# A change to a kernel

A Trainium2 kernel in raw Bass. Each change is traced through the code before it is run; then its result is given, and at the end why.

## The inputs

From the reference program:

~~~python
kernel_name = 'mk_gnn_preln_d2_gnn_r32_9a9099'
~~~

The reference program's inputs, by name, type and shape:

~~~text
x: float32 [50000, 128]
src: int32 [100000]
dst: int32 [100000]
edge_attr_64: float32 [1650000, 64]
L0_gnn_Wl1: float32 [128, 128]
L0_gnn_bl1: float32 [128]
L0_gnn_Wr1: float32 [128, 128]
L0_gnn_Wlh: float32 [2, 128, 128]
L0_gnn_blh: float32 [2, 128]
L0_gnn_Wrh: float32 [2, 128, 128]
L1_gnn_W: float32 [128, 128]
L1_gnn_att_src: float32 [128]
L1_gnn_att_dst: float32 [128]
L1_gnn_bias: float32 [128]
L1_gnn_We: float32 [64, 128]
L1_gnn_be: float32 [128]
~~~

## The kernel

This version passes the check below. Parts that the changes do not touch are left out, as marked.

~~~python
import concourse.bass as bass
from concourse import mybir
from contextlib import ExitStack
F32 = mybir.dt.float32
BF16 = mybir.dt.bfloat16
I32 = mybir.dt.int32
ALU = mybir.AluOpType
ACT = mybir.ActivationFunctionType
AX = mybir.AxisListType
P = 128
N = 50000
E = 100000
D = 128
TILE = 2 * P
NG = -(-N // TILE)
NPAD = NG * TILE
TAIL = N - (NG - 1) * TILE
BEYOND = 1 << 20
NW = 3
SG = 4
NSG = NG // SG
SW = 2 * SG + 1
NWIN = NSG * SW
CH = 5
# ... lines 25 to 35 stand in the diff
NAT_P, NAT = 125, 800
CW = 132
FAR = float(1 << 18)
NOWHERE = -1000.0
BIG = 2.0 ** 126
CUT = 2.0 ** 100
LAYERS = 3
EP = (E // (RUN + 1) + 2) * (RUN + 1)
class Step:
    def __init__(self, i, off):
        if i is not None and off < 0:
            i, off = i - 1, off + UNROLL
        self.i, self.off = i, off
        self.t = off if i is None else UNROLL * i + off
# ... lines 50 to 55 stand in the diff
        own = off // SG * SW + 2 * self.k
        self.w = own if i is None else WRING * i + own
        self.win = [(own + n) % WRING for n in range(NW)]
        self.new = range(0 if self.k == 0 else 1, NW)
    def at(self, d):
        return Step(self.i, self.off + d)
    def uses(self, ring):
        return self.off // ring if self.i is None else (UNROLL // ring) * self.i + self.off // ring
def steps(eng, late, body):
    for t in range(UNROLL):
        body(Step(None, t))
    with eng.Fori(1, NG // UNROLL) as i:
        for off in range(UNROLL):
            body(Step(i, off))
    for t in range(NG // UNROLL * UNROLL, NG + late):
        body(Step(None, t))
def ahead(s, d):
    return [s.at(k) for k in range(d + 1)] if s.i is None and s.t == 0 else [s.at(d)]
def in_phase(q):
    return NG // DEEP + (q < NG % DEEP)
def gathered(q):
    return NW if q % SG == 0 else NW - 1
def columns(n):
    return (P, P + P) if n == 0 else (0, P) if n == SW - 1 else (0, TILE)
def wait(eng, sem, value):
    if not isinstance(value, int) or value > 0:
        eng.wait_ge(sem, value)
class Count:
    def __init__(self, sem):
        self.sem, self.base, self.per, self.i, self.n = sem, 0, 0, 0, 0
    def begin(self, per, i):
        self.per, self.i, self.n = per, i, 0
    def inc(self, instruction, by=1):
# ... lines 89 to 92 left out
    def at(self, n):
        return self.i * self.per + (self.base + n)
# ... lines 95 to 97 left out
def build(nc, x, src, dst, wl1, bl1, wr1, wlh, blh, wrh, w_gat, att_s, att_d, bias, out):
    ctx = ExitStack()
    with ctx:
        def sb(name, shape, dt=F32):
            return ctx.enter_context(nc.sbuf_tensor(name, shape, dt))
# ... lines 103 to 109 left out
        x1_d = nc.dram_tensor("x1_d", [NPAD, D], F32).ap()
        ident = sb("ident", [P, P])
# ... lines 112 to 115 left out
        iota_b = sb("iota_b", [P, TILE], BF16)
# ... lines 117 to 160 left out
        flag = sb("flag", [1, 1], I32)
        place = sb("place", [P, NG, CH])
        vals = sb("vals", [P, NG, CH, 4], BF16)
        cmask = sb("cmask", [P, 2, CH, TILE], BF16)
        placed = sb("placed", [P, NWIN, 4])
# ... lines 166 to 186 stand in the diff
        mv = sb("mv", [P, 2, 2, 2])
        std = sb("std", [P, 2, 2])
# ... lines 189 to 213 stand in the diff
        g_dst = sb("g_dst", [P, CW])
        g_sum = sb("g_sum", [P, CW])
# ... lines 216 to 223 left out
        w_idx = sb("w_idx", [P, 1], I32)
# ... lines 225 to 232 left out
        bank = [ctx.enter_context(nc.psum_tensor(f"bank{i}", [P, 512], F32)) for i in range(8)]
        ps_agg = [bank[0], bank[1]]
# ... lines 235 to 244 stand in the diff
                 "wt_ps wt_cp first_ps idx_g cm_done pl_ps pl_cp prep_end "
# ... lines 246 to 254 stand in the diff
        S = {n: sem(n) for n in names}
        row_ld = [sem(f"row_ld{q}") for q in range(DEEP)]
        def rows_there(eng, g, ph):
            eng.wait_ge(row_ld[g.q], 16 * gathered(g.q) * ((ph - 1) * in_phase(g.q) + g.uses(DEEP) + 1))
        block = ctx.enter_context(nc.Block())
        def tab_rows(t, p):
            return tab[p][bass.ds(t * (2 * TILE), 2 * TILE), :].rearrange("(j p r) d -> p j (r d)", j=2, r=2)
        def node_rows(a, t):
            return a[bass.ds(t * TILE, TILE), :].rearrange("(j p) d -> p j d", j=2)
        def sync_program(eng):
# ... lines 265 to 281 left out
            for to in edges:
                eng.dma_start(to[E:EP].rearrange("(p a) -> p a", p=2), pad[:, :]).then_inc(S["edge_st"], 16)
# ... lines 284 to 287 left out
            eng.wait_ge(S["flag_rdy"], 1)
# ... lines 289 to 293 left out
        def fast_sync(eng):
            def load_x(s):
# ... lines 296 to 298 left out
                else:
                    eng.dma_start(xin[:, s.r, :, :], node_rows(x, s.t)).then_inc(ld, 16)
            def store(o, ph):
                eng.wait_ge(S["g_cp"], ph * NG + o.t + 1)
                eng.wait_ge(S["u_cp"], ph * NG + o.t + 1)
                eng.dma_start(tab_rows(o.t, ph % 2), gu[:, o.r, :, :]).then_inc(S[f"st{o.r}"], 16)
            def phase0(s):
                for g in ahead(s, 2):
                    if g.there:
                        wait(eng, S["h_a"], g.t - RING + 1)
# ... lines 309 to 313 left out
            for ph in range(1, LAYERS + 1):
                ka = (ph - 1) * NG
                for r in range(RING):
                    eng.wait_ge(S[f"st{r}"], 16 * (ph * NG // RING))
                def load(g):
                    wait(eng, S["h_v"], ka + g.t - RING + 1)
                    eng.dma_start(own[:, g.r, :, :], tab_rows(g.t, (ph - 1) % 2)).then_inc(S[f"own_ld{g.r}"], 16)
                    if ph == LAYERS:
                        wait(eng, S["x1_v"], g.t - RING + 1)
                        load_x(g)
                def phase(s):
# ... lines 325 to 329 left out
                    if ph == LAYERS and s.at(-1).there:
                        o = s.at(-1)
                        eng.wait_ge(S["x1b_v"], o.t + 1)
                        eng.dma_start(node_rows(x1_d, o.t), x1b[:, o.b, :, :]).then_inc(S[f"stx{o.b}"], 16)
                    if ph == LAYERS and s.at(-5).there:
                        o = s.at(-5)
                        eng.wait_ge(S["g_cp"], ph * NG + o.t + 1)
                        eng.dma_start(node_rows(tab_c, o.t), gu[:, o.r, :, 0:CW]).then_inc(S[f"st{o.r}"], 16)
                if ph == LAYERS:
                    eng.wait_ge(S["h_a"], NG)
                    eng.wait_ge(S["one_v"], 1)
                steps(eng, 5 if ph == LAYERS else 3, phase)
            for r in range(RING):
                eng.wait_ge(S[f"st{r}"], 16 * ((LAYERS + 1) * NG // RING))
# ... lines 344 to 362 stand in the diff
            g = S["const_g"]
            eng.memset(ident[:, :], 0.0).then_inc(g, 1)
            eng.iota(iota_i[:, :], pattern=[[1, RUN]], base=0, channel_multiplier=0).then_inc(g, 1)
            eng.iota(part_i[:, :], pattern=[[P, 2]], base=0, channel_multiplier=1).then_inc(g, 1)
            eng.memset(xin[:, :, :, :], 0.0).then_inc(g, 1)
            eng.wait_ge(g, 1)
            eng.affine_select(out=ident[:, :], in_=ident[:, :], compare_op=ALU.not_equal, fill=1.0,
                              base=0, pattern=[[-1, P]], channel_multiplier=1).then_inc(g, 1)
            eng.memset(shift_m[:, :], 0.0).then_inc(S["shift_g"], 1)
            eng.wait_ge(S["shift_g"], 1)
            eng.affine_select(out=shift_m[:, :], in_=shift_m[:, :], compare_op=ALU.not_equal, fill=1.0,
                              base=1, pattern=[[-1, HALF]], channel_multiplier=1).then_inc(S["shift_g"], 1)
            eng.memset(rows[:, :, :], 0.0).then_inc(S["zrow"], 1)
# ... lines 376 to 384 left out
            eng.affine_select(out=low[:, :], in_=low[:, :], compare_op=ALU.is_ge, fill=1.0,
                              base=0, pattern=[[1, P]], channel_multiplier=-1).then_inc(S["low_g"], 1)
# ... lines 387 to 389 left out
            for q in range(2):
                eng.indirect_dma_start(out=row_d[:, q, :], out_offset=None,
                                       in_=dst.rearrange("(p a) -> p a", a=NAT),
                                       in_offset=bass.IndirectOffsetOnAxis(ap=row_i[:, q:q + 1], axis=0)
                                       ).then_inc(S["row_ld"], 16)
# ... lines 395 to 397 left out
            for q in range(2):
                for a, to in zip(view, (run_s, run_d)):
                    eng.indirect_dma_start(out=to[:, q, :], out_offset=None, in_=a,
                                           in_offset=bass.IndirectOffsetOnAxis(ap=start_i[:, q:q + 1], axis=1)
                                           ).then_inc(S["run_ld"], 16)
            eng.wait_ge(S["flag_rdy"], 1)
# ... lines 404 to 408 left out
        def fast_gpsimd(eng):
            eng.wait_ge(S["zrow"], 2)
            for ph in range(1, LAYERS + 2):
                ka = (ph - 1) * NG
                for r in range(RING):
                    eng.wait_ge(S[f"st{r}"], 16 * (ph * NG // RING))
                table = tab[(ph - 1) % 2] if ph <= LAYERS else tab_c
                width = D if ph <= LAYERS else CW
                last = 2 * NPAD - 1 if ph <= LAYERS else NPAD - 1
# ... lines 418 to 424 stand in the diff
                        wait(eng, S["pv_done"], s.t - DEEP + 2)
                    if s.i is not None:
# ... lines 427 to 433 stand in the diff
                    eng.wait_ge(S["agg_done"], LAYERS * NG)
                steps(eng, 0, gathers)
        def scalar_program(eng):
            for n in range(7):
                eng.wait_ge(S["wt_ps"], n + 1)
                to = wcat[:, n // 2, (n % 2) * D:(n % 2 + 1) * D] if n < 6 else w_t[:, :]
                eng.activation(to, bank[n][:, 0:P], ACT.Copy).then_inc(S["wt_cp"], 1)
            eng.activation(wg[:, 0:D], w_raw[:, 6, :], ACT.Copy).then_inc(S["wt_cp"], 1)
            eng.wait_ge(S["wt_ps"], 8)
            eng.activation(wg[:, D:D + 2], bank[0][:, 0:2], ACT.Copy).then_inc(S["wg_cp"], 1)
            for q in range(2):
                for k in range(4):
# ... lines 446 to 448 left out
                    to = place[:, :, :].rearrange("p (t u) c -> p t u c", u=2)[:, :, q, :] if k == 0 else \
                        vals[:, :, :, k - 1].rearrange("p (t u) c -> p t u c", u=2)[:, :, q, :]
                    eng.activation(to, view, ACT.Copy).then_inc(S["pl_cp"], 1)
            eng.wait_ge(S["flag_rdy"], 1)
# ... lines 453 to 457 left out
        def fast_scalar(eng):
            def norm_scale(g, k):
                eng.wait_ge(S["ln_v"], k + 1)
                eng.activation(std[:, g.b, :], mv[:, g.b, :, 1], ACT.Sqrt, bias=eps[:, 0:1]).then_inc(S["ln_a"], 1)
            def norm(g, k, kb, tile, at):
                eng.wait_ge(S["nmr_v"], k + 1)
                wait(eng, S["tr_done"], kb + g.t - 1)
                for j in range(2):
                    a = eng.activation(h[:, g.b, j * D:(j + 1) * D], tile[:, at, j, :], ACT.Relu,
                                       bias=nmr[:, g.b, j:j + 1], scale=rstd[:, g.b, j:j + 1])
                a.then_inc(S["h_a"], 1)
            def ht_copy(g, kb):
                eng.wait_ge(S["tr_done"], kb + g.t + 1)
                wait(eng, S["dense_done"], kb + g.t - 1)
                eng.activation(h_t[:, g.b, :], ps_t[g.b][:, 0:2 * P], ACT.Copy).then_inc(S["ht_cp"], 1)
            def g_copy(g, kb, width=D):
                eng.wait_ge(S["dense_done"], kb + g.t + 1)
                wait(eng, S[f"st{g.r}"], 16 * (kb // RING + g.uses(RING)))
                eng.activation(gu[:, g.r, :, 0:width], pair(ps_g[g.b], width, TILE), ACT.Copy).then_inc(S["g_cp"], 1)
            def phase0(s):
# ... lines 478 to 483 left out
                if s.at(-4).there:
                    g_copy(s.at(-4), 0)
# ... lines 486 to 498 stand in the diff
                kb = ph * NG
                def phase(s):
                    if ph == LAYERS and s.at(-2).there:
                        norm(s.at(-2), NG + s.t - 2, kb, x1, s.b)
                    if ph == LAYERS and s.at(-3).there:
                        ht_copy(s.at(-3), kb)
                    o = s.at(-3 if ph < LAYERS else -5)
# ... lines 506 to 512 stand in the diff
                    if ph == LAYERS and s.at(-1).there:
                        norm_scale(s.at(-1), NG + s.t - 1)
# ... lines 515 to 546 stand in the diff
            for n in range(7):
                eng.transpose(bank[n][:, 0:P], w_raw[:, n, :], ident[:, :]).then_inc(S["wt_ps"], 1)
# ... lines 549 to 551 left out
            eng.transpose(bank[7][:, 0:NAT_P], first[:, :], ident[0:NAT_P, 0:NAT_P]).then_inc(S["first_ps"], 1)
# ... lines 553 to 557 left out
            for q in range(2):
                for k in range(4):
# ... lines 560 to 563 left out
                    for c in range(CH):
                        m = eng.transpose(bank[n % 4 + 2][:, c * HALF:(c + 1) * HALF],
                                          qty[:, k, c * P:(c + 1) * P], ident[0:HALF, 0:HALF])
                    m.then_inc(S["prep_p"], 1)
            eng.wait_ge(S["flag_v"], 1)
            eng.matmul(bank[1][0:1, 0:8], ones[:, 0:1], stat[:, :], start=True, stop=True).then_inc(S["flag_ps"], 1)
            eng.wait_ge(S["flag_rdy"], 1)
# ... lines 571 to 575 left out
        def fast_tensor(eng):
            eng.wait_ge(S["pl_cp"], 8)
# ... lines 578 to 585 stand in the diff
                    for c in cs:
                        a = (w - BAND[c]) * P
                        m = eng.matmul(to[:, at:at + 3], cmask[:, s.b, c, a:a + P],
                                       vals[:, bass.ds(s.t, 1), c, 0:3].rearrange("p t v -> p (t v)"),
                                       start=(c == cs[0] and (w > 0 or s.k == 0)),
                                       stop=(c == cs[-1] and (w < NW - 1 or s.k == SG - 1)))
                m.then_inc(S["pl_ps"], 1)
            def turn_h(g, kb, ready, n):
                eng.wait_ge(ready, n)
                wait(eng, S["ht_cp"], kb + g.t - 1)
                for j in range(2):
                    m = eng.transpose(ps_t[g.b][:, j * P:(j + 1) * P], h[:, g.b, j * D:(j + 1) * D], ident[:, :])
                m.then_inc(S["tr_done"], 1)
            def dense(g, kb, w_g, w_u, width):
                eng.wait_ge(S["ht_cp"], kb + g.t + 1)
                wait(eng, S["g_cp"], kb + g.t - 1)
                if w_u is not None:
                    wait(eng, S["u_cp"], kb + g.t - 1)
# ... lines 604 to 618 left out
            for ph in range(1, LAYERS + 1):
                kb = ph * NG
                ka = (ph - 1) * NG
                def phase(s):
                    if s.there:
                        eng.wait_ge(S["mask_done"], ka + s.t + 1)
                        wait(eng, S["z_v"], ka + s.t - 1)
                        rows_there(eng, s, ph)
                        for w, j, m0 in ((0, 0, 0), (1, 0, 1), (1, 1, 2), (2, 1, 3)):
                            c0 = P * (1 - m0 % 2)
# ... lines 629 to 631 left out
                            if m0 == 1:
                                eng.wait_ge(S[f"own_ld{s.r}"], 16 * (ka // RING + s.uses(RING) + 1))
                            if m0 % 2:
                                m = eng.matmul(ps_agg[s.b][:, j * TILE:j * TILE + D], ident[:, :],
                                               own[:, s.r, j, 0:D], start=False, stop=True)
                        m.then_inc(S["agg_done"], 1)
                    if ph < LAYERS:
                        if s.at(-1).there:
                            turn_h(s.at(-1), kb, S["h_v"], ka + s.t)
# ... lines 641 to 645 left out
                        if s.at(-4).there:
                            dense(s.at(-4), kb, wg[:, :], None, D + 2)
# ... lines 648 to 689 stand in the diff
            eng.memset(ones[:, :], 1.0).then_inc(S["const_v"], 1)
            eng.memset(eps[:, :], 1e-5).then_inc(S["const_v"], 1)
# ... lines 692 to 697 left out
                eng.wait_ge(S["prep_seq"], seq[0])
            op(eng.tensor_copy(iota[:, :], iota_i[:, :]))
# ... lines 700 to 707 stand in the diff
            op(eng.tensor_scalar(even[:, :], odd_i[:, :], -1.0, 1.0, ALU.mult, ALU.add))
            op(eng.memset(zero4[:, :], 0.0))
            op(eng.memset(lead[:, :], 0.0))
            eng.wait_ge(S["zrow"], 1)
            eng.memset(rows[:, :, D:D + 1], 1.0).then_inc(S["zrow"], 1)
# ... lines 713 to 717 left out
            op(eng.tensor_reduce(stat[0:NAT_P, 0:1], cmp_n[:, :], AX.X, ALU.add))
# ... lines 719 to 731 left out
            eng.wait_ge(S["row_ld"], 32)
# ... lines 733 to 793 left out
            eng.sem_inc(S["flag_v"], 1)
            eng.wait_ge(S["flag_ps"], 1)
# ... lines 796 to 806 left out
            eng.sem_inc(S["flag_rdy"], 1)
# ... lines 808 to 813 left out
        def fast_vector(eng, op):
# ... lines 815 to 834 left out
            def scale(g, k):
# ... lines 836 to 848 left out
            def phase0(s):
                if s.there:
                    eng.wait_ge(S[f"x_ld{s.r}"], 16 * (s.uses(RING) + 1))
# ... lines 852 to 862 left out
            eng.wait_ge(S["prep_end"], NSG)
# ... lines 864 to 871 left out
            def masks(g, to, io, done, w, value):
                if w not in g.new:
                    return
                a, b = columns(2 * g.k + w)
                node = dcol[:, bass.ds(g.w + w, 1)]
                if value is None:
                    m = eng.tensor_scalar(to[:, g.win[w] % MRING, a:b], io[:, a:b], node, None, ALU.is_equal)
                else:
                    m = eng.tensor_scalar(to[:, g.win[w], a:b], io[:, a:b], node, value, ALU.not_equal, ALU.mult)
                if w == NW - 1:
                    m.then_inc(S[done], 1)
            for ph in range(1, LAYERS + 1):
                ka = (ph - 1) * NG
                kb = ph * NG
                if ph == LAYERS:
                    for r in range(RING):
                        eng.wait_ge(S[f"st{r}"], 16 * (ph * NG // RING))
                    eng.memset(gu[:, :, :, D + 2:CW], 1.0).then_inc(S["one_v"], 1)
                def phase(s):
                    def mask_part(w):
                        g = s.at(1)
                        if g.there:
                            if w == 0:
                                wait(eng, S["agg_done"], ka + g.t - 1)
# ... lines 896 to 907 left out
                    if s.there:
                        mask_part(0)
                        inv_t = inv[:, bass.ds(s.t, 1), :].rearrange("p t j -> p (t j)")
                        if ph == 1:
                            eng.wait_ge(S["cnt_v"], k + 1)
                            eng.reciprocal(inv_t, cnt[:, :]).then_inc(S["inv_v"], 1)
# ... lines 914 to 917 left out
                        wait(eng, S["h_v"], k)
# ... lines 919 to 925 left out
                    if s.there:
                        if ph < LAYERS:
                            to = h[:, s.b, :].rearrange("p (j d) -> p j d", j=2)
                            eng.wait_ge(S["tr_done"], kb + s.t - 1)
                        else:
                            to = act[:, :, :]
# ... lines 932 to 936 left out
                    if ph == LAYERS:
                        if s.there:
                            eng.wait_ge(S["h_v"], k + 1)
                            eng.wait_ge(S[f"x_ld{s.r}"], 16 * (NG // RING + s.uses(RING) + 1))
                            wait(eng, S["h_a"], NG + s.t - 1)
                            eng.tensor_tensor(x1[:, s.b, :, :], act[:, :, :], xin[:, s.r, :, :], ALU.add
                                              ).then_inc(S["x1_v"], 1)
                        o = s.at(-1)
                        if o.there:
                            scale(o, NG + o.t)
                            wait(eng, S[f"stx{o.b}"], 16 * o.uses(2))
                            eng.tensor_tensor(x1b[:, o.b, :, :], x1[:, o.b, :, :],
                                              b_bc[:, LAYERS, :].unsqueeze(1).to_broadcast([P, 2, D]), ALU.add
                                              ).then_inc(S["x1b_v"], 1)
# ... lines 951 to 1023 stand in the diff
            return rows_ if w is None else rows_[:, 0:w]
        def node_loop(eng, body):
# ... lines 1026 to 1066 left out
        def general_gpsimd(eng):
            stored = {0: 32, 1: 32, 2: 32, 3: 48}
            v_base = 0
            for ph in range(LAYERS + 1):
# ... lines 1071 to 1075 left out
                with eng.Fori(0, NE) as i:
# ... lines 1077 to 1083 left out
                    eng.sem_inc(S["turn"], 1)
                    for to, frm, c in ((g_row, table, 0), (g_sum, gen_s, 1), (g_dst, table, 1))[:k]:
                        rw.inc(eng.indirect_dma_start(out=to[:, :], out_offset=None, in_=frm,
                                                      in_offset=bass.IndirectOffsetOnAxis(ap=se[:, c:c + 1], axis=0),
                                                      bounds_check=N - 1, oob_is_err=False), 16)
                    eng.wait_ge(S["ge_v"], i * v_n + (v_base + v_n))
                    eng.sem_inc(S["turn"], 1)
# ... lines 1091 to 1095 left out
                    eng.sem_inc(S["turn"], 1)
# ... lines 1097 to 1099 left out
        def general_scalar(eng):
            v_base = m_base = 0
            for ph in range(LAYERS + 2):
                vn = NODE_V[ph]
                mn = NODE_M[ph]
                if ph == LAYERS + 1:
                    with eng.Fori(0, NE) as i:
                        eng.wait_ge(S["ge_v"], i * 18 + (8 * NE * LAYERS + 16))
                        eng.activation(g1[:, 6:7], g1[:, 5:6], ACT.Exp).then_inc(S["ge_a"], 1)
# ... lines 1109 to 1111 left out
                        eng.activation(wide[:, :], bank[2][:, 0:P], ACT.Copy).then_inc(S["ge_a"], 1)
# ... lines 1113 to 1185 left out
        def general_vector(eng):
# ... lines 1187 to 1242 left out
            for ph in range(LAYERS + 2):
# ... lines 1244 to 1251 left out
                def body(t, n):
# ... lines 1253 to 1269 left out
                    elif ph <= LAYERS:
# ... lines 1271 to 1275 left out
                        to = g_node[:, 0:D] if ph < LAYERS else wide[:, :]
# ... lines 1277 to 1324 left out
~~~

## The check

Each version is built for the chip and then run in the instruction-level simulator with its race detector on. The run must end, and the outputs must be finite and agree with the reference within bounds. A version can fail by a data race, a semaphore race, a deadlock, NaN or inf, wrong values, a read of memory that it has not written, or a refusal by the build. The simulator fills memory that was never written with NaN and refuses most reads of bytes that still belong to an earlier tile.

## Change 1, to the kernel above

~~~diff
--- before.py
+++ after.py
@@ -25,11 +25,13 @@
 RUN = CH * P
 BAND = [0, 0, 1, 1, 1]
 HALF = NG // 2
-UNROLL = 8
+UNROLL = 12
 WRING = UNROLL // SG * SW
-MRING = 6
+MRING = SW
 RING = 4
-DEEP = 8
+DEEP = 12
+GRING = UNROLL // SG
+NRING = 6
 NT = -(-N // P)
 NE = -(-E // P)
 TAIL_T = N - (NT - 1) * P
@@ -50,6 +52,8 @@
         self.b = off % 2
         self.r = off % RING
         self.q = off % DEEP
+        self.n = off % NRING
+        self.g = off // SG % GRING
         self.there = i is not None or 0 <= off < NG
         self.last = i is None and off == NG - 1
         self.k = off % SG
@@ -166,21 +170,22 @@
         idx = sb("idx", [P, NWIN], I32)
         dcol = sb("dcol", [P, NWIN])
         empty = sb("empty", [P, NWIN])
-        ibuf = sb("ibuf", [P, DEEP, NW], I32)
+        ibuf = sb("ibuf", [P, GRING, SW], I32)
         rows = sb("rows", [P, WRING, CW])
-        own = sb("own", [P, RING, 2, 2 * D])
+        sage = sb("sage", [P, 26 * D * 2])
+        own = sage[:, 0:2048].rearrange("p (r j d) -> p r j d", r=RING, j=2)
         xin = sb("xin", [P, RING, 2, D])
         mask = sb("mask", [P, MRING, TILE])
-        h = sb("h", [P, 2, 2 * D])
-        h_t = sb("h_t", [P, 2, 2 * P])
-        gu = sb("gu", [P, RING, 2, 2 * D])
+        gu = sage[:, 2048:4096].rearrange("p (r j d) -> p r j d", r=RING, j=2)
+        h = sage[:, 4096:4608].rearrange("p (b d) -> p b d", b=2)
+        h_t = sage[:, 4608:5120].rearrange("p (b d) -> p b d", b=2)
+        act = sage[:, 5120:5376].rearrange("p (j d) -> p j d", j=2)
+        zed = sage[:, 5376:5632].rearrange("p (j d) -> p j d", j=2)
+        x1 = sage[:, 5632:6144].rearrange("p (b j d) -> p b j d", b=2, j=2)
+        x1b = sage[:, 6144:6656].rearrange("p (b j d) -> p b j d", b=2, j=2)
         early = gu[0:HALF, :, :, :].rearrange("p r j d -> p (r j d)")
         w_hi = early[:, 0:RUN]
         w_d = early[:, RUN:3 * RUN].rearrange("p (q e) -> p q e", q=2)
-        act = sb("act", [P, 2, D])
-        zed = sb("zed", [P, 2, D])
-        x1 = sb("x1", [P, 2, 2, D])
-        x1b = sb("x1b", [P, 2, 2, D])
         cnt = sb("cnt", [P, 2])
         inv = sb("inv", [P, NG, 2])
         bst = sb("bst", [P, 2, 6])
@@ -189,25 +194,29 @@
         rstd = sb("rstd", [P, 2, 2])
         nmr = sb("nmr", [P, 2, 2])
         own_c = sb("own_c", [P, DEEP, 2, CW])
-        x1c = sb("x1c", [P, DEEP, 2, D])
         cut = sb("cut", [P, WRING, TILE], BF16)
-        ident_b = sb("ident_b", [P, P], BF16)
-        ident_2 = sb("ident_2", [P, P])
-        node_of = sb("node_of", [P, 2, 4 * P])
-        mx = sb("mx", [P, 2])
-        top = sb("top", [P, 2])
-        zs = sb("zs", [P, 2, 2])
-        adm = sb("adm", [P, 2, 3, 2])
-        dself = sb("dself", [P, 2, 2])
-        pself = sb("pself", [P, 2, 2])
-        own_p = sb("own_p", [P, 2, 2, D + 3])
-        ez = sb("ez", [P, NW])
-        el = sb("el", [P, NW])
-        ed = sb("ed", [P, 2, NW])
-        prob = sb("prob", [P, 2, 4 * P])
+        prob = sage[:, 0:2304].rearrange("p (w n) -> p w n", w=SW)
+        node_of = sage[:, 2304:3840].bitcast(BF16).rearrange("p (r e) -> p r e", r=NRING)
+        x1c = sage[:, 3840:5376].rearrange("p (r j d) -> p r j d", r=NRING, j=2)
+        res = sage[:, 5376:5888].rearrange("p (b j d) -> p b j d", b=2, j=2)
+        part_o = sage[:, 5888:6144].rearrange("p (j d) -> p j d", j=2)
+        score = mask
+        mx = sb("mx", [P, 2 * SG])
+        top = sb("top", [P, 2 * SG])
+        zs = sb("zs", [P, 2, 2 * SG])
+        lead_s = sb("lead_s", [P, 2 * SG])
+        adm = sb("adm", [P, 2 * SG, 2])
+        adm_r = sb("adm_r", [P, 2 * SG, 2])
+        adm_b = sb("adm_b", [P, 2 * SG, 2, 3], BF16)
+        dself = sb("dself", [P, 2 * SG])
+        pself = sb("pself", [P, 2 * SG])
+        pself_2 = sb("pself_2", [P, GRING, 2 * SG])
+        edge_v = sb("edge_v", [P, SW, 2])
+        ez = sb("ez", [P, SW])
+        el = sb("el", [P, SW])
+        ed = sb("ed", [P, GRING, SW])
         dsum = sb("dsum", [P, 2])
         rden = sb("rden", [P, 2])
-        res = sb("res", [P, 2, 2, D])
         low = sb("low", [P, P])
         se = sb("se", [P, 2], I32)
         g_row = sb("g_row", [P, CW])
@@ -235,10 +244,10 @@
         ps_t = [bank[2], bank[3]]
         ps_g = [bank[4], bank[5]]
         ps_u = [bank[6], bank[7]]
-        ps_place = [bank[0], bank[1]]
+        ps_place = [bank[0], bank[1], bank[0]]
         ps_z = [bank[0], bank[1]]
-        ps_e = [bank[4], bank[5]]
-        ps_o = [bank[6], bank[7]]
+        ps_e = bank[2]
+        ps_o = bank[4:8]
         def pair(bk, w=D, stride=D):
             return bk[:, 0:2 * stride].rearrange("p (j w) -> p j w", j=2)[:, :, 0:w]
         names = ("const_g const_v prep_v prep_p prep_ld nat_ld nxt_ld wt_ld row_ld run_ld "
@@ -246,9 +255,9 @@
                  "x_ld0 x_ld1 x_ld2 x_ld3 own_ld0 own_ld1 own_ld2 own_ld3 ibuf_cp mask_done agg_done cnt_v inv_v "
                  "z_v h_v ln_v ln_a rs_v nmr_v h_a tr_done ht_cp dense_done g_cp u_cp st0 st1 st2 "
                  "st3 x1_v x1b_v stx0 stx1 "
-                 "one_v turn cl0 cl1 cl2 cl3 cl4 cl5 cl6 cl7 cut_v zm_done mx_v mt_a ad_a nm_v br_done ed_v "
-                 "ls_v pf_a os_a pr_a "
-                 "pv_done res_v cs_v es_v cd_v bn_v out0 out1 zrow ident_bv flag_v flag_ps wg_cp flag_rdy "
+                 "one_v turn cl0 cl1 cl2 cl3 cl4 cl5 cl6 cl7 cl8 cl9 cl10 cl11 cx0 cx1 cx2 cx3 cx4 cx5 cut_v sc_a zm_done "
+                 "mx_v mt_a ad_a fs_v pf_a br_done hs_v pr_a t1_v "
+                 "pv_done res_v cd_v bn_v out0 out1 zrow flag_v flag_ps wg_cp flag_rdy "
                  "ge_ld0 ge_rows0 ge_st0 ge_ld1 ge_rows1 ge_st1 ge_ld2 ge_rows2 ge_st2 ge_ld3 ge_rows3 ge_st3 "
                  "gn_ld0 gn_st0 gn_ld1 gn_st1 gn_ld2 gn_st2 gn_ld3 gn_st3 gn_ld4 gn_st4 ge_v ge_a ge_m gn_v gn_a "
                  "gn_m low_g edge_st prep_seq turn_v turn_s chain_v chain_ps shift_g").split()
@@ -344,19 +353,22 @@
             for b in range(2):
                 eng.wait_ge(S[f"stx{b}"], 16 * (NG // 2))
             def phase_c(s):
-                for g in ahead(s, 3):
+                for g in ahead(s, 4):
                     if g.there:
                         wait(eng, S["res_v"], g.t - DEEP + 1)
                         eng.dma_start(own_c[:, g.q, :, :], node_rows(tab_c, g.t)).then_inc(S[f"cl{g.q}"], 16)
-                        eng.dma_start(x1c[:, g.q, :, :], node_rows(x1_d, g.t)).then_inc(S[f"cl{g.q}"], 16)
-                o = s.at(-3)
+                g = s.at(-3)
+                if g.there:
+                    wait(eng, S["res_v"], g.t - NRING + 1)
+                    eng.dma_start(x1c[:, g.n, :, :], node_rows(x1_d, g.t)).then_inc(S[f"cx{g.n}"], 16)
+                o = s.at(-8)
                 if o.there:
                     eng.wait_ge(S["res_v"], o.t + 1)
                     if o.last:
                         eng.dma_start(out[N - TAIL:N, :], res[0:TAIL, o.b, 0, :]).then_inc(S[f"out{o.b}"], 16)
                     else:
                         eng.dma_start(node_rows(out, o.t), res[:, o.b, :, :]).then_inc(S[f"out{o.b}"], 16)
-            steps(eng, 3, phase_c)
+            steps(eng, 8, phase_c)
             for b in range(2):
                 eng.wait_ge(S[f"out{b}"], 16 * NG // 2)
         def gpsimd_program(eng):
@@ -418,7 +430,7 @@
                 def gathers(s):
                     if not s.there:
                         return
-                    eng.wait_ge(S["ibuf_cp"], ka + s.t + 1)
+                    eng.wait_ge(S["ibuf_cp"], (ph - 1) * NSG + s.uses(SG) + 1)
                     if ph <= LAYERS:
                         wait(eng, S["agg_done"], ka + s.t - DEEP + 2)
                     else:
@@ -427,7 +439,8 @@
                         eng.sem_inc(S["turn"], 1)
                     for w in s.new:
                         eng.indirect_dma_start(out=rows[:, s.win[w], 0:width], out_offset=None, in_=table,
-                                               in_offset=bass.IndirectOffsetOnAxis(ap=ibuf[:, s.q, w:w + 1], axis=0),
+                                               in_offset=bass.IndirectOffsetOnAxis(
+                                                   ap=ibuf[:, s.g, 2 * s.k + w:2 * s.k + w + 1], axis=0),
                                                bounds_check=last, oob_is_err=False
                                                ).then_inc(row_ld[s.q], 16)
                 if ph == LAYERS + 1:
@@ -486,13 +499,15 @@
                 o = s.at(-2)
                 if o.there and o.k == SG - 1:
                     eng.wait_ge(S["pl_ps"], o.t + 1)
-                    eng.activation(placed[:, bass.ds(o.w - 2 * o.k, SW), :].rearrange("p w v -> p (w v)"),
-                                   ps_place[o.off // SG % 2][:, 0:SW * 4], ACT.Copy).then_inc(S["prep_end"], 1)
+                    eng.activation(placed[:, bass.ds(o.w - 2 * o.k, SW), 0:3],
+                                   ps_place[o.g][:, 0:SW * 4].rearrange("p (w v) -> p w v", v=4)[:, :, 0:3],
+                                   ACT.Copy).then_inc(S["prep_end"], 1)
             steps(eng, 4, phase0)
             def idx_copy(g, ph):
-                wait(eng, row_ld[g.q], 16 * gathered(g.q) * ((ph - 1) * in_phase(g.q) + g.uses(DEEP)))
-                n0 = g.new[0]
-                eng.activation(ibuf[:, g.q, n0:NW], idx[:, bass.ds(g.w + n0, NW - n0)], ACT.Copy,
+                for n in range(SG):
+                    f = g.at(n)
+                    wait(eng, row_ld[f.q], 16 * gathered(f.q) * ((ph - 1) * in_phase(f.q) + f.uses(DEEP)))
+                eng.activation(ibuf[:, g.g, :], idx[:, bass.ds(g.w, SW)], ACT.Copy,
                                scale=1.0 if ph <= LAYERS else 0.5).then_inc(S["ibuf_cp"], 1)
             eng.wait_ge(S["idx_g"], 1)
             for ph in range(1, LAYERS + 1):
@@ -506,7 +521,7 @@
                     if o.there:
                         g_copy(o, kb, D if ph < LAYERS else D + 2)
                     for g in ahead(s, 4):
-                        if g.there:
+                        if g.there and g.k == 0:
                             idx_copy(g, ph)
                     if ph < LAYERS and s.at(-1).there:
                         ht_copy(s.at(-1), kb)
@@ -515,32 +530,36 @@
                 steps(eng, 5 if ph == LAYERS else 3, phase)
             def phase_c(s):
                 for g in ahead(s, 4):
-                    if g.there:
+                    if g.there and g.k == 0:
                         idx_copy(g, LAYERS + 1)
                 if s.there:
-                    eng.wait_ge(S[f"cl{s.q}"], 32 * (s.uses(DEEP) + 1))
-                    wait(eng, S["br_done"], s.t - 1)
-                    eng.activation(adm[:, s.b, 0, :], own_c[:, s.q, :, D + 1], ACT.Copy).then_inc(S["ad_a"], 1)
+                    eng.wait_ge(S["cut_v"], s.t + 1)
+                    rows_there(eng, s, LAYERS + 1)
+                    wait(eng, S["zm_done"], s.t - 2)
+                    for w in s.new:
+                        a, b = columns(2 * s.k + w)
+                        m = eng.activation(score[:, 2 * s.k + w, a:b], cut[:, s.win[w], a:b], ACT.Identity,
+                                           bias=rows[:, s.win[w], D:D + 1])
+                    m.then_inc(S["sc_a"], 1)
                 o = s.at(-1)
                 if o.there:
-                    eng.wait_ge(S["nm_v"], o.t + 1)
-                    eng.activation(pself[:, o.b, :], dself[:, o.b, :], ACT.Exp).then_inc(S["pf_a"], 1)
-                    eng.wait_ge(S["pf_a"], o.t + 1)
-                    wait(eng, S["pv_done"], o.t - 1)
-                    for j in range(2):
-                        a = eng.activation(own_p[:, o.b, j, :], own_c[:, o.q, j, 0:D + 3], ACT.Copy,
-                                           scale=pself[:, o.b, j:j + 1])
-                    a.then_inc(S["os_a"], 1)
-                    eng.wait_ge(S["ed_v"], o.t + 1)
-                    for w, at, n, c0 in ((0, 0, P, P), (1, P, TILE, 0), (2, 3 * P, P, 0)):
-                        a = eng.activation(prob[:, o.b, at:at + n], cut[:, o.win[w], c0:c0 + n], ACT.Exp,
-                                           bias=ed[:, o.b, w:w + 1])
-                    a.then_inc(S["pr_a"], 1)
-                if s.there:
-                    eng.wait_ge(S["mx_v"], s.t + 1)
-                    eng.activation(node_of[:, s.b, :], ps_z[s.b][:, :], ACT.Identity, scale=1.0 / CUT,
+                    eng.wait_ge(S["mx_v"], o.t + 1)
+                    wait(eng, S["br_done"], o.uses(SG) - 1)
+                    eng.activation(node_of[:, o.n, :], ps_z[o.b][:, :], ACT.Identity, scale=1.0 / CUT,
                                    bias=ones[:, 0:1]).then_inc(S["mt_a"], 1)
-            steps(eng, 1, phase_c)
+                    if s.k == 0:
+                        eng.wait_ge(S["fs_v"], 10 * o.uses(SG) + 5)
+                        eng.activation(pself[:, :], dself[:, :], ACT.Exp).then_inc(S["pf_a"], 1)
+                o = s.at(-5)
+                if o.there:
+                    eng.wait_ge(S["hs_v"], 4 * o.uses(SG) + 4)
+                    wait(eng, S["pv_done"], o.t - 2)
+                    for w in o.new:
+                        a, b = columns(2 * o.k + w)
+                        m = eng.activation(prob[:, 2 * o.k + w, a:b], cut[:, o.win[w], a:b], ACT.Exp,
+                                           bias=ed[:, o.g, 2 * o.k + w:2 * o.k + w + 1])
+                    m.then_inc(S["pr_a"], 1)
+            steps(eng, 5, phase_c)
         def tensor_program(eng):
             eng.wait_ge(S["const_g"], 5)
             eng.wait_ge(S["wt_ld"], 16 * 13)
@@ -578,8 +597,8 @@
             def placing(s):
                 eng.wait_ge(S["cm_done"], s.t + 1)
                 if s.k == 0:
-                    wait(eng, S["prep_end"], s.uses(SG) - 1)
-                to = ps_place[s.off // SG % 2]
+                    wait(eng, S["prep_end"], s.uses(SG) - (s.g > 0))
+                to = ps_place[s.g]
                 for w in range(NW):
                     cs = [c for c in range(CH) if w - BAND[c] in (0, 1)]
                     at = 4 * (2 * s.k + w)
@@ -648,42 +667,40 @@
                 steps(eng, 5 if ph == LAYERS else 3, phase)
             eng.wait_ge(S["g_cp"], (LAYERS + 1) * NG)
             eng.wait_ge(S["z_v"], LAYERS * NG)
-            eng.wait_ge(S["ident_bv"], 2)
             def phase_c(s):
                 if s.there:
-                    eng.wait_ge(S["cut_v"], s.t + 1)
+                    eng.wait_ge(S["sc_a"], s.t + 1)
                     wait(eng, S["mt_a"], s.t - 1)
-                    rows_there(eng, s, LAYERS + 1)
-                    for w, j, m0 in ((0, 0, 0), (1, 0, 1), (1, 1, 2), (2, 1, 3)):
-                        to = ps_z[s.b][:, m0 * P:(m0 + 1) * P]
-                        c0 = P * (1 - m0 % 2)
-                        eng.matmul(to, rows[:, s.win[w], D:D + 1].to_broadcast([P, P]), ident[:, :],
-                                   start=True, stop=False)
-                        m = eng.matmul(to, cut[:, s.win[w], c0:c0 + P], ident_b[:, :], start=False, stop=True)
+                    for j in range(2):
+                        for n in range(2):
+                            m = eng.transpose(ps_z[s.b][:, j * TILE + n * P:j * TILE + (n + 1) * P],
+                                              score[:, 2 * s.k + j + n, (1 - n) * P:(2 - n) * P], ident[:, :])
                     m.then_inc(S["zm_done"], 1)
-                o = s.at(-1)
-                if o.there:
-                    eng.wait_ge(S["mt_a"], o.t + 1)
-                    eng.wait_ge(S["ad_a"], o.t + 1)
-                    eng.wait_ge(S["nm_v"], o.t + 1)
-                    wait(eng, S["ed_v"], o.t - 1)
-                    for w, j, m0 in ((0, 0, 0), (1, 0, 1), (1, 1, 2), (2, 1, 3)):
-                        m = eng.matmul(ps_e[o.b][:, 2 * w:2 * w + 2], node_of[:, o.b, m0 * P:(m0 + 1) * P],
-                                       adm[:, o.b, 0:2, j], start=(m0 != 2), stop=(m0 != 1))
-                    m.then_inc(S["br_done"], 1)
-                o = s.at(-2)
+                o = s.at(-6)
                 if o.there:
                     eng.wait_ge(S["pr_a"], o.t + 1)
-                    wait(eng, S["res_v"], o.t - 1)
-                    eng.wait_ge(S["os_a"], o.t + 1)
-                    for w, j, m0 in ((0, 0, 0), (1, 0, 1), (1, 1, 2), (2, 1, 3)):
-                        to = ps_o[o.b][:, j * TILE:j * TILE + D + 3]
-                        eng.matmul(to, prob[:, o.b, m0 * P:(m0 + 1) * P], rows[:, o.win[w], 0:D + 3],
-                                   start=(m0 % 2 == 0), stop=False)
-                        if m0 % 2:
-                            m = eng.matmul(to, ident_2[:, :], own_p[:, o.b, j, :], start=False, stop=True)
+                    wait(eng, S["res_v"], o.t - SG + 1)
+                    for j in range(2):
+                        for n in range(2):
+                            m = eng.matmul(ps_o[o.k][:, j * TILE:j * TILE + D + 3],
+                                           prob[:, 2 * o.k + j + n, (1 - n) * P:(2 - n) * P],
+                                           rows[:, o.win[j + n], 0:D + 3], start=(n == 0), stop=(n == 1))
                     m.then_inc(S["pv_done"], 1)
-            steps(eng, 2, phase_c)
+                o = s.at(-1)
+                if o.there and s.k == 0:
+                    eng.wait_ge(S["mt_a"], o.t + 1)
+                    eng.wait_ge(S["fs_v"], 10 * o.uses(SG) + 10)
+                    wait(eng, S["hs_v"], 4 * o.uses(SG))
+                    for w in range(SW):
+                        for h in (w - 1, w):
+                            if 0 <= h < 2 * SG:
+                                f = o.at(h // 2 - SG + 1)
+                                at = (h % 2) * TILE + (w - h) * P
+                                m = eng.matmul(ps_e[:, 6 * w:6 * w + 6], node_of[:, f.n, at:at + P],
+                                               adm_b[:, h, :, :].rearrange("p v k -> p (v k)"),
+                                               start=(h == max(w - 1, 0)), stop=(h == min(w, 2 * SG - 1)))
+                    m.then_inc(S["br_done"], 1)
+            steps(eng, 6, phase_c)
         def vector_program(eng):
             eng.memset(pad[:, :], BEYOND)
             eng.memset(d_nxt[:, :], N).then_inc(S["const_v"], 1)
@@ -700,8 +717,6 @@
             op(eng.tensor_copy(part[:, :], part_i[:, :]))
             op(eng.tensor_scalar(iota_c[:, :], iota[:, 0:NW * P], -128.0, None, ALU.add))
             op(eng.tensor_scalar(iota_b[:, :], iota[:, 0:TILE], 0.0, None, ALU.add))
-            eng.tensor_copy(ident_b[:, :], ident[:, :]).then_inc(S["ident_bv"], 1)
-            eng.tensor_scalar(ident_2[:, :], ident[:, :], 2.0, None, ALU.mult).then_inc(S["ident_bv"], 1)
             op(eng.tensor_scalar(thr[:, 0:1], part[:, 0:1], 2.0 * TILE, None, ALU.mult))
             op(eng.tensor_scalar(thr[:, 1:2], part[:, 0:1], 2.0 * TILE, float(TILE), ALU.mult, ALU.add))
             op(eng.tensor_scalar(odd_i[:, :], part_i[0:HALF, 0:1], 1, None, ALU.bitwise_and))
@@ -951,73 +966,114 @@
                             shift(o, NG + o.t)
                 steps(eng, 4 if ph == LAYERS else 3, phase)
             def phase_c(s):
-                o, f = s.at(-1), s.at(-3)
-                k = s.t
-                oc = own_c[:, s.q, :, :]
                 def cut_part(g, w):
-                    if w == 0:
-                        wait(eng, S["pr_a"], g.t - DEEP + 2)
-                    masks(g, cut, iota_b, "cut_v", w, -CUT)
+                    if g.there:
+                        if w == 0:
+                            wait(eng, S["pr_a"], g.t - DEEP + 2)
+                        masks(g, cut, iota_b, "cut_v", w, -CUT)
                 if s.i is None and s.t == 0:
                     for g in (s, s.at(1)):
                         for w in range(NW):
                             cut_part(g, w)
+                o = s.at(-1)
+                front = o.there and s.k == 0
+                if front:
+                    for n in range(SG):
+                        f = s.at(n - SG)
+                        eng.wait_ge(S[f"cl{f.q}"], 16 * (f.uses(DEEP) + 1))
+                    q0 = s.at(-SG).q
+                    oc = own_c[:, q0:q0 + SG, :, :].rearrange("p r j c -> p (r j) c")
+                    base = 10 * o.uses(SG)
+                    fs = S["fs_v"]
+                    wait(eng, S["br_done"], o.uses(SG))
+                    eng.wait_ge(S["mx_v"], o.t + 1)
+                    eng.tensor_tensor(top[:, :], mx[:, :], oc[:, :, D], ALU.max).then_inc(fs, 1)
+                    wait(eng, S["pf_a"], o.uses(SG))
+                    eng.tensor_tensor(zs[:, 1, :], oc[:, :, D], oc[:, :, D + 1], ALU.add)
+                    eng.tensor_copy(adm[:, :, 0], oc[:, :, D + 1])
+                cut_part(s.at(2), 0)
+                if front:
+                    eng.wait_ge(fs, base + 1)
+                    eng.tensor_tensor(zs[:, 0, :], top[:, :], oc[:, :, D + 1], ALU.add).then_inc(fs, 1)
+                cut_part(s.at(2), 1)
+                if front:
+                    eng.wait_ge(fs, base + 2)
+                    eng.scalar_tensor_tensor(adm[:, :, 1], zs[:, 0, :], 0.2, zs[:, 0, :], ALU.mult, ALU.max
+                                             ).then_inc(fs, 1)
+                    eng.scalar_tensor_tensor(lead_s[:, :], zs[:, 1, :], 0.2, zs[:, 1, :], ALU.mult, ALU.max
+                                             ).then_inc(fs, 1)
+                cut_part(s.at(2), 2)
+                if front:
+                    eng.wait_ge(fs, base + 4)
+                    eng.tensor_tensor(dself[:, :], lead_s[:, :], adm[:, :, 1], ALU.subtract).then_inc(fs, 1)
+                    eng.tensor_copy(adm_b[:, :, :, 0], adm[:, :, :]).then_inc(fs, 1)
+                r = s.at(-7)
+                ps_r = ps_o[r.k]
+                if r.there:
+                    eng.wait_ge(S["pv_done"], r.t + 1)
+                    if r.k == 0:
+                        eng.wait_ge(S["fs_v"], 10 * r.uses(SG) + 10)
+                    eng.scalar_tensor_tensor(dsum[:, :], pair(ps_r, D + 3, TILE)[:, :, D + 2], 1e-16,
+                                             pself_2[:, r.g, 2 * r.k:2 * r.k + 2], ALU.add, ALU.add
+                                             ).then_inc(S["cd_v"], 1)
+                if front:
+                    eng.wait_ge(fs, base + 6)
+                    eng.tensor_tensor(adm_r[:, :, :], adm[:, :, :], adm_b[:, :, :, 0], ALU.subtract).then_inc(fs, 1)
+                if r.there:
+                    wait(eng, S["res_v"], r.t)
+                    for j in range(2):
+                        m = eng.scalar_tensor_tensor(part_o[:, j, :], own_c[:, r.q, j, 0:D],
+                                                     pself_2[:, r.g, 2 * r.k + j:2 * r.k + j + 1],
+                                                     ps_r[:, j * TILE:j * TILE + D], ALU.mult, ALU.add)
+                    m.then_inc(S["t1_v"], 1)
+                if front:
+                    eng.wait_ge(fs, base + 7)
+                    eng.tensor_copy(adm_b[:, :, :, 1], adm_r[:, :, :]).then_inc(fs, 1)
+                if r.there:
+                    eng.wait_ge(S["cd_v"], 2 * r.t + 1)
+                    eng.reciprocal(rden[:, :], dsum[:, :]).then_inc(S["cd_v"], 1)
+                if front:
+                    eng.wait_ge(fs, base + 8)
+                    eng.tensor_tensor(adm_b[:, :, :, 2], adm_r[:, :, :], adm_b[:, :, :, 1], ALU.subtract
+                                      ).then_inc(fs, 1)
+                    eng.wait_ge(S["pf_a"], o.uses(SG) + 1)
+                    eng.tensor_scalar(pself_2[:, o.g, :], pself[:, :], 2.0, None, ALU.mult).then_inc(fs, 1)
+                b = s.at(-2)
+                back = b.there and s.k == 1
+                pse = ps_e[:, 0:6 * SW]
+                hs = S["hs_v"]
+                if back:
+                    at = 4 * b.uses(SG)
+                    w0 = b.win[0] - 2 * b.k
+                    eng.wait_ge(S["br_done"], b.uses(SG) + 1)
+                    eng.tensor_reduce(edge_v[:, :, :].rearrange("p w v -> p (w v)"),
+                                      pse.rearrange("p (a k) -> p a k", k=3), AX.X, ALU.add).then_inc(hs, 1)
                 if s.there:
-                    eng.wait_ge(S[f"cl{s.q}"], 32 * (s.uses(DEEP) + 1))
-                    eng.tensor_tensor(zs[:, 1, :], oc[:, :, D], oc[:, :, D + 1], ALU.add).then_inc(S["cs_v"], 1)
-                    eng.wait_ge(S["zm_done"], k + 1)
-                    eng.tensor_reduce(mx[:, :], ps_z[s.b][:, :].rearrange("p (j e) -> p j e", j=2), AX.X, ALU.max
-                                      ).then_inc(S["mx_v"], 1)
-                if o.there:
-                    pse = ps_e[o.b][:, 0:2 * NW].rearrange("p (w v) -> p w v", w=NW)
-                    eng.wait_ge(S["br_done"], o.t + 1)
-                    eng.tensor_tensor(ez[:, :], rows[:, o.win[0]:o.win[0] + NW, D], pse[:, :, 0], ALU.add
-                                      ).then_inc(S["es_v"], 1)
-                if s.there:
-                    eng.wait_ge(S["mx_v"], k + 1)
-                    eng.tensor_tensor(top[:, :], mx[:, :], oc[:, :, D], ALU.max).then_inc(S["cs_v"], 1)
-                if o.there:
-                    eng.wait_ge(S["es_v"], 2 * o.t + 1)
-                    eng.scalar_tensor_tensor(el[:, :], ez[:, :], 0.2, ez[:, :], ALU.mult, ALU.max
-                                             ).then_inc(S["es_v"], 1)
-                if s.there:
-                    eng.wait_ge(S["cs_v"], 3 * k + 2)
-                    eng.tensor_tensor(zs[:, 0, :], top[:, :], oc[:, :, D + 1], ALU.add).then_inc(S["cs_v"], 1)
-                if o.there:
-                    eng.wait_ge(S["es_v"], 2 * o.t + 2)
-                    wait(eng, S["pr_a"], o.t - 1)
-                    eng.tensor_tensor(ed[:, o.b, :], el[:, :], pse[:, :, 1], ALU.subtract).then_inc(S["ed_v"], 1)
-                if s.there:
-                    eng.wait_ge(S["cs_v"], 3 * k + 3)
-                    wait(eng, S["br_done"], k - 1)
-                    eng.scalar_tensor_tensor(adm[:, s.b, 1:3, :], zs[:, :, :], 0.2, zs[:, :, :], ALU.mult, ALU.max
-                                             ).then_inc(S["ls_v"], 1)
-                if s.at(2).there:
-                    cut_part(s.at(2), 0)
-                if s.there:
-                    eng.wait_ge(S["ls_v"], k + 1)
-                    wait(eng, S["pf_a"], k - 1)
-                    eng.tensor_tensor(dself[:, s.b, :], adm[:, s.b, 2, :], adm[:, s.b, 1, :], ALU.subtract
-                                      ).then_inc(S["nm_v"], 1)
-                if f.there:
-                    eng.wait_ge(S["pv_done"], f.t + 1)
-                    eng.tensor_scalar(dsum[:, :], pair(ps_o[f.b], D + 3, TILE)[:, :, D + 2], 1e-16, None, ALU.add
-                                      ).then_inc(S["cd_v"], 1)
-                if s.at(2).there:
-                    cut_part(s.at(2), 1)
-                if f.there:
-                    eng.wait_ge(S["cd_v"], 2 * f.t + 1)
-                    eng.reciprocal(rden[:, :], dsum[:, :]).then_inc(S["cd_v"], 1)
-                if s.at(2).there:
-                    cut_part(s.at(2), 2)
-                if f.there:
-                    eng.wait_ge(S["cd_v"], 2 * f.t + 2)
-                    wait(eng, S[f"out{f.b}"], 16 * f.uses(2))
-                    for j in range(2):
-                        m = eng.scalar_tensor_tensor(res[:, f.b, j, :], ps_o[f.b][:, j * TILE:j * TILE + D],
-                                                     rden[:, j:j + 1], x1c[:, f.q, j, :], ALU.mult, ALU.add)
+                    eng.wait_ge(S["zm_done"], s.t + 1)
+                    eng.tensor_reduce(mx[:, 2 * s.k:2 * s.k + 2], ps_z[s.b][:, :].rearrange("p (j e) -> p j e", j=2),
+                                      AX.X, ALU.max).then_inc(S["mx_v"], 1)
+                if back:
+                    eng.wait_ge(hs, at + 1)
+                    eng.tensor_tensor(ez[:, :], rows[:, w0:w0 + SW, D], edge_v[:, :, 0], ALU.add).then_inc(hs, 1)
+                if r.there:
+                    eng.wait_ge(S["cd_v"], 2 * r.t + 2)
+                    eng.wait_ge(S["t1_v"], r.t + 1)
+                    eng.wait_ge(S[f"cx{r.n}"], 16 * (r.uses(NRING) + 1))
+                    wait(eng, S[f"out{r.b}"], 16 * r.uses(2))
+                    m = eng.scalar_tensor_tensor(res[:, r.b, 0, :], part_o[:, 0, :], rden[:, 0:1],
+                                                 x1c[:, r.n, 0, :], ALU.mult, ALU.add)
+                if back:
+                    eng.wait_ge(hs, at + 2)
+                    eng.scalar_tensor_tensor(el[:, :], ez[:, :], 0.2, ez[:, :], ALU.mult, ALU.max).then_inc(hs, 1)
+                if r.there:
+                    m = eng.scalar_tensor_tensor(res[:, r.b, 1, :], part_o[:, 1, :], rden[:, 1:2],
+                                                 x1c[:, r.n, 1, :], ALU.mult, ALU.add)
                     m.then_inc(S["res_v"], 1)
-            steps(eng, 3, phase_c)
+                if back:
+                    eng.wait_ge(hs, at + 3)
+                    wait(eng, S["pr_a"], b.t - DEEP + 1)
+                    eng.tensor_tensor(ed[:, b.g, :], el[:, :], edge_v[:, :, 1], ALU.subtract).then_inc(hs, 1)
+            steps(eng, 7, phase_c)
         NODE_V, NODE_M, NODE_A = (4, 5, 5, 12, 12), (0, 2, 2, 4, 0), (2, 1, 1, 4, 1)
         def tile_of(a, t, w=None):
             rows_ = a[bass.ds(t * P, P), :] if not isinstance(t, int) else a[t * P:(t + 1) * P, :]
~~~

### Trace

1. Hunks in order.
- Constants: `UNROLL` 12, `WRING` 27, `MRING` 9, `DEEP` 12, `GRING` 3, `NRING` 6; `Step` gains `n`, `g`.
- `ibuf` per group; `own`, `gu`, `h`, `h_t`, `act`, `zed`, `x1`, `x1b` become views of `sage`.
- `prob`, `node_of`, `x1c`, `res`, `part_o` alias `sage`; `score = mask`.
- `ps_place` banks 0, 1, 0; `ps_e` bank 2; `ps_o` banks 4 to 7; new semaphores.
- Sync `phase_c`: `own_c` 4 ahead, `x1c` 3 behind, store 8 behind.
- Gathers and `idx_copy` work per group; `placed` copy narrows to 3 columns; `prep_end` wait changes.
- Scalar, tensor and vector `phase_c` rewritten; `ident_b`, `ident_2` removed.

2. Counts. NG = 196, NSG = 49. The loop covers t = 12..191 and the tail starts at 192 = 16·12, so `q`, `g`, `n` stay in phase. `in_phase(q)` = 16 + (q < 4), matching tail q = 0..3. Each `fs_v` block has ten increments, each `hs_v` block four. The counts agree.

3. Placing. Group G waits `prep_end >= G - (g > 0)`. G = 2 (bank 0) waits 1, the copy of group 0. G = 3 (bank 0, g = 0) waits 3, the copy of group 2. G = 4 (bank 1) waits 3 and needs 2. Every bank reuse is covered. The bank-0 copy for G = 2 overlaps only writes that wait on it.

4. `ibuf`. `idx_copy` for group G overwrites the slot of G−3 and waits, for n = 0..3, `row_ld[f.q]` at `f.uses(DEEP)` earlier uses: all gathers of steps t−12..t−9. In the layers, scalar step s copies for s+4 and needs gathers up to s−5, long issued. Gather t waits `ibuf_cp >= (ph-1)*49 + G + 1`, one increment per group. Columns `2k+w` ≤ 8 fit `SW`.

5. `rows` ring in phase C. Gather t waits `pv_done >= t - 10`, so PV of steps ≤ t−11. For k < 3 step t rewrites window 2k+2, read by t−12 and t−11: covered. For k = 3, t−11 is one more than needed. Does this deadlock? PV of o runs at tensor step o+6; gather t needs tensor step t−5, and `sc_a` of t needs gather t. Tensor step t−5 comes earlier, so no cycle. Vector's `ez` read of group G rows precedes `hs_v` 4G+4, then `pr_a`, then `pv_done`, so the same wait covers it.

6. `cut`. `cut_part(s.at(2), 0)` waits `pr_a >= g.t - 10`, i.e. prob of s−9, done at scalar step s−4. The score reads of `cut` for those steps come earlier on scalar, with waits between. Closed by that line.

7. `score`. Step t writes windows 2k+w. Previous readers: transposes of t−4 and t−3 (window 2k+2), covered by `zm_done >= t - 2`. Transposes at j = n = 0 read window 2k columns P:2P, written at k = 0 through `columns(0)` or by the step before. Last window reads 0:P, matching `columns(8)`. `mask` was last read by layer matmuls; the gathers wait `agg_done >= LAYERS*NG` and `rows_there` carries that to scalar.

8. Cycle test at a group boundary, s = 4. Vector front waits `mx_v >= 4` (own step 3). Scalar step 4 waits `cut_v >= 5` (vector step 2), `mx_v >= 4`, `fs_v >= 5`, then increments `pf_a`; vector waits `pf_a >= 1` after increment 9. Tensor step 4 waits `sc_a >= 5`, `mt_a >= 3`, then `mt_a >= 4`, `fs_v >= 10`. Vector reaches 10 before its `zm_done >= 5` wait. Step 5: vector back waits `br_done >= 1`; scalar step 5 prob for o = 0 waits `hs_v >= 4`, given at the end of vector step 5, which needs `zm_done >= 6`, hence `sc_a >= 6`, issued at the top of scalar step 5. No cycle. Tail: front at s = 196, back at 197, result at 202 < 203; all are reached.

9. `node_of` slot `o.n` was used by o−6. The wait is `br_done >= G - 1`, covering groups ≤ G−2. For o = 4G+2, o−6 = 4G−4 lies in group G−1; for o = 4G+3, o−6 = 4G−3 also does. With real numbers: o = 6 writes slot 0, read by the group-0 `ps_e` matmuls at tensor step 4, and the wait is `br_done >= 0`, skipped. Is it ordered otherwise? The write waits `mx_v >= 7`, which follows `zm_done >= 7` from tensor step 6, issued after the step-4 matmuls. The Trainium skill, "PSUM — Partial Sum Buffer", states that matmuls start and complete in program order. Also vector step 5 waited `br_done >= 1` before its step-6 `mx_v` increment. Closed by that chain.

10. Same-engine vector hazards. `mx` is read by `top` at s = 4 and columns 0:2 are rewritten later in step 4, after waits on `fs >= base+1`. `zs[:, 1]` and `adm[:, :, 0]` carry no increment, but their readers wait on `fs` increments of later vector instructions (base+2, base+4). `dsum` for r+1 is rewritten after `cd_v >= 2r+2` was waited; `part_o` waits `res_v >= r.t`; `rden` is written after that wait. `pself_2` slot g: readers of G−3 are long past `res_v` waits. `ed` slot waits `pr_a >= b.t - 11`; b = 4G+3 gives 4G−8, all of group G−3.

11. PSUM. `ps_e`: windows use disjoint columns and each group finishes before the next `start`. Rewrite waits `hs_v >= 4G`. `ps_o[o.k]` waits `res_v >= o.t - 3`. In `ps_z`, the scalar read waits `mx_v`, and the rewrite waits `mt_a >= t - 1`. Bank 2 as `ps_t` was finished before `g_cp` reached its total. The loop variable `h` is local to tensor `phase_c`.

12. Aliases across phases. `x1c` spans 3840:5376: the end of `gu`, `h`, `h_t`, `act`. Sync loads it after waiting all `st` totals (after `g_cp`, `dense_done`, `ht_cp`) and `stx` (after `x1b_v`, after reads of `act`). `prob` (0:2304) and `node_of` (2304:3840) cover `own` and `gu`; scalar writes follow `rows_there`, whose gathers waited `st{r}` at 16·4·49. The `z_v` reads of `own` are left out. `res` and `part_o` cover `zed`, `x1`; they follow `pv_done`, and `res` also the `cx` wait. `x1c` slot reuse waits `res_v >= t - 5`; `own_c` waits `res_v >= t - 11`, and `oc` slices q0 = 0, 4, 8 do not wrap.

13. Unwritten reads. PV reads of `prob` mirror the score pattern; rewrite waits `pv_done >= o.t - 2`. Readers of `placed` are left out; the old copy took a fourth PSUM column that the placing matmuls do not write. Space: `rows` +4752 B, `own_c` +4224, `cut` +4608, `mask` +3072, against −8192 `x1c`, −4096 `node_of`, −4096 `prob`, −2048 `res`, −2096 `own_p`: net shrinkage. Semaphores grow by about twelve; whether the count or the loop registers fit is not shown.

14. No printed fault survives. The riskiest access is the `node_of` rewrite with the short `br_done` wait, closed by `eng.wait_ge(S["mx_v"], o.t + 1)`; next come the unincremented `zs`/`adm` writes. The forecast is a pass, with a data race as the main alternative.

Verdict before the run: it passes the check (chance of passing: 62 in 100).

### Result

The version passed the check. It also gave the right result on a Trainium2 chip.

## Why change 1 passed

A near version failed with a data race:

~~~text
PsumBankConflict: PSUM bank conflict (core 0): PE WRITE(bank0) and the earlier Activation READ(bank0) both use PSUM bank 0, partitions 0-31, and nothing orders them: the earlier instruction is Activation instruction #78 and engine PE is only synchronized with Activation instructions through #75.
Prior Instruction I-3848 : ACT Activation out=[dt.float32@placed_set:R[Activation_tmp_3846][[1764, 128], [4, 9], [1, 3]]] in=[dt.float32@bank0_set+256:[[512, 128], [4, 9], [1, 3]], 0, 1, 0] func=ActivationFunctionType.Copy  update:S[prep_end]++1
[cut]
~~~

From that version to this one:

~~~diff
--- before.py
+++ after.py
@@ -245,5 +245,5 @@
         ps_g = [bank[4], bank[5]]
         ps_u = [bank[6], bank[7]]
-        ps_place = [bank[0][:, 0:TILE], bank[1][:, 0:TILE], bank[0][:, TILE:2 * TILE]]
+        ps_place = [bank[0], bank[1], bank[0]]
         ps_z = [bank[0], bank[1]]
         ps_e = bank[2]
@@ -544,5 +544,5 @@
                 o = s.at(-1)
                 if o.there:
-                    eng.wait_ge(S["zm_done"], o.t + 1)
+                    eng.wait_ge(S["mx_v"], o.t + 1)
                     wait(eng, S["br_done"], o.uses(SG) - 1)
                     eng.activation(node_of[:, o.n, :], ps_z[o.b][:, :], ACT.Identity, scale=1.0 / CUT,
@@ -598,5 +598,5 @@
                 eng.wait_ge(S["cm_done"], s.t + 1)
                 if s.k == 0:
-                    wait(eng, S["prep_end"], s.uses(SG) - 1)
+                    wait(eng, S["prep_end"], s.uses(SG) - (s.g > 0))
                 to = ps_place[s.g]
                 for w in range(NW):
@@ -672,5 +672,4 @@
                     eng.wait_ge(S["sc_a"], s.t + 1)
                     wait(eng, S["mt_a"], s.t - 1)
-                    wait(eng, S["mx_v"], s.t - 1)
                     for j in range(2):
                         for n in range(2):
~~~

The weakest place was the placing ring. `UNROLL // SG` is now 3, so `ps_place` has three slots on two banks, and groups 2 and 3 both land in bank 0. The deciding rule comes from the Trainium skill, "PSUM — Partial Sum Buffer": two engines on one bank and quadrant collide even at different addresses, so the guard goes by bank.

The line that holds is `wait(eng, S["prep_end"], s.uses(SG) - (s.g > 0))`. At group 3, `s.g` is 0 and the wait is for 3 copies, which includes the ScalarE copy of group 2 out of bank 0. Groups with `s.g` 1 or 2 wait for G−1 copies, and the last earlier user of their bank is group G−3 for `s.g` 1 (bank 1) and group G−2 for `s.g` 2 (bank 0).

The near version gave slot 2 the columns `TILE:2 * TILE` of bank 0 and waited for `s.uses(SG) - 1` everywhere. At group 3 that is 2 copies, which leaves group 2's copy unordered. The message shows that read: `bank0_set+256`, into `placed_set`, incrementing `S[prep_end]`. The PE write is likely the first placing matmul of a group with `s.g` 0; the message is cut before naming it. Message and skill page agree. In the earlier kernel the same `- 1` wait was enough because `s.off // SG % 2` alternated the banks strictly.

The trace in hindsight. Step 3 decided it: it ran groups 2, 3 and 4 and found that `- (s.g > 0)` makes group 3 wait for group 2's copy. Step 14 ranked the `node_of` rewrite as riskiest, while the near version broke at the placing wait. The pass settles step 13's doubt about semaphore count and loop registers, and its left-out readers of `placed`. Step 12 rested partly on left-out lines, the `z_v` reads of `own`; the race detector reported nothing there.

To carry over. When a change to the unroll gives a PSUM ring more slots than banks, list the bank of each slot across the wrap and check that each group's first matmul waits for the last copy out of that bank. Disjoint columns of one bank do not separate two engines.
